# Re-staged loads and re-ordered prologue across engines, with weight rounding and the arctanh chain moved to GpSimd and the hidden-loop scale step split in three

A Trainium2 kernel in raw Bass, reviewed for correctness before it was run.

## The reference

~~~python
import numpy as np
import jax
import jax.numpy as jnp
def _softmax(x, axis=-1):
    return jax.nn.softmax(x, axis=axis)
def _gelu(x):
    return jax.nn.gelu(x, approximate=True)
def _silu(x):
    return jax.nn.silu(x)
def _sigmoid(x):
    return jax.nn.sigmoid(x)
def _layernorm(x, axis=-1, eps=1e-05):
    m = jnp.mean(x, axis=axis, keepdims=True)
    v = jnp.var(x, axis=axis, keepdims=True)
    return (x - m) / jnp.sqrt(v + eps)
def _scatter_add(tgt, idx, src, axis=0):
    return tgt.at[idx].add(src)
def _segment_sum(src, seg, n):
    return jax.ops.segment_sum(src, seg, n)
kernel_name = 'mk_adaln_ffn_d1_seqx_r8_ff8b64'
def setup_inputs(seed: int=0):
    np.random.seed(seed)
    _w = jnp.asarray
    def _rec_inputs():
        import jax
        import jax.numpy as jnp
        _rk = jax.random.key(seed)
        x = -7.109e-05 + 0.9999 * jax.random.normal(jax.random.fold_in(_rk, 1), (32, 32, 256), jnp.float32)
        _lenS = 32 - jax.random.randint(jax.random.fold_in(_rk, 7), (32,), 0, max(1, 32 // 4) + 1, jnp.int32)
        _lenS2 = 32 - jax.random.randint(jax.random.fold_in(_rk, 8), (32,), 0, max(1, 32 // 4) + 1, jnp.int32)
        itok_B_1_198 = jax.random.randint(jax.random.fold_in(_rk, 11), (32,), 1, 199, jnp.int32)
        return (x, itok_B_1_198)
    x, itok_B_1_198 = _rec_inputs()
    def _L0_cond_setup():
        import jax, jax.numpy as jnp
        import numpy as np
        B, C, T = (128, 32, 256)
        S, D = (200, 32)
        key = jax.random.key(seed)
        k1, k2, k3 = jax.random.split(key, 3)
        x = jax.random.normal(k1, (B, C, T), dtype=jnp.float32)
        conditions = jax.random.randint(k2, (B,), 0, S, dtype=jnp.int64)
        weights = jax.random.normal(k3, (S, C, D), dtype=jnp.float32) / jnp.sqrt(jnp.float32(C))
        return {'x': x, 'conditions': conditions, 'weights': weights}
    _L0_cond_all = _L0_cond_setup()
    _L0_cond_in = {k: v for k, v in _L0_cond_all.items() if k in ('weights',)}
    del _L0_cond_all
    def _L0_ffn_setup():
        import jax, jax.numpy as jnp
        import numpy as np
        EPS = 1e-08
        def _rmsnorm(x, g):
            return g * (x * jax.lax.rsqrt(jnp.mean(x * x, axis=-1, keepdims=True) + EPS))
        def _act_quant(x):
            scale = 127.0 / jnp.clip(jnp.max(jnp.abs(x), axis=-1, keepdims=True), 0.0001, None)
            y = jnp.clip(jnp.round(x * scale), -128, 127) / scale
            return x + jax.lax.stop_gradient(y - x)
        def _ternary_quant(w):
            s = jnp.mean(jnp.abs(w))
            wq = jnp.round(jnp.tanh(w / (s + EPS))) * jnp.arctanh(s)
            return w + jax.lax.stop_gradient(wq - w)
        def _linear_bit(x, w, g):
            xq = _act_quant(_rmsnorm(x, g))
            wq = _ternary_quant(w)
            return jnp.einsum('bsd,od->bso', xq, wq)
        key = jax.random.key(seed)
        k = jax.random.split(key, 4)
        B, S, D, H = (4, 256, 256, 1024)
        std_up = float(np.sqrt(2.0 / (D + H)))
        std_dn = float(np.sqrt(2.0 / (H + D)))
        return {'x': jax.random.normal(k[0], (B, S, D), dtype=jnp.float32), 'w1': jax.random.normal(k[1], (H, D), dtype=jnp.float32) * std_up, 'g1': jnp.ones((D,), dtype=jnp.float32), 'w2': jax.random.normal(k[2], (H, D), dtype=jnp.float32) * std_up, 'g2': jnp.ones((D,), dtype=jnp.float32), 'w3': jax.random.normal(k[3], (D, H), dtype=jnp.float32) * std_dn, 'g3': jnp.ones((H,), dtype=jnp.float32)}
    _L0_ffn_all = _L0_ffn_setup()
    _L0_ffn_in = {k: v for k, v in _L0_ffn_all.items() if k in ('w1', 'g1', 'w2', 'g2', 'w3', 'g3')}
    del _L0_ffn_all
    return {'x': x, 'itok_B_1_198': itok_B_1_198, 'L0_cond_weights': _L0_cond_in['weights'], 'L0_ffn_w1': _L0_ffn_in['w1'], 'L0_ffn_g1': _L0_ffn_in['g1'], 'L0_ffn_w2': _L0_ffn_in['w2'], 'L0_ffn_g2': _L0_ffn_in['g2'], 'L0_ffn_w3': _L0_ffn_in['w3'], 'L0_ffn_g3': _L0_ffn_in['g3']}
def reference(x, itok_B_1_198, L0_cond_weights, L0_ffn_w1, L0_ffn_g1, L0_ffn_w2, L0_ffn_g2, L0_ffn_w3, L0_ffn_g3):
    import jax
    import jax.numpy as jnp
    def _L0_cond_ref(x, conditions, weights):
        import jax, jax.numpy as jnp
        import numpy as np
        B, C, T = (128, 32, 256)
        S, D = (200, 32)
        w = weights[conditions]
        return jnp.einsum('bct,bcd->bdt', x, w)
    def _L0_ffn_ref(x, w1, g1, w2, g2, w3, g3):
        import jax, jax.numpy as jnp
        import numpy as np
        EPS = 1e-08
        def _rmsnorm(x, g):
            return g * (x * jax.lax.rsqrt(jnp.mean(x * x, axis=-1, keepdims=True) + EPS))
        def _act_quant(x):
            scale = 127.0 / jnp.clip(jnp.max(jnp.abs(x), axis=-1, keepdims=True), 0.0001, None)
            y = jnp.clip(jnp.round(x * scale), -128, 127) / scale
            return x + jax.lax.stop_gradient(y - x)
        def _ternary_quant(w):
            s = jnp.mean(jnp.abs(w))
            wq = jnp.round(jnp.tanh(w / (s + EPS))) * jnp.arctanh(s)
            return w + jax.lax.stop_gradient(wq - w)
        def _linear_bit(x, w, g):
            xq = _act_quant(_rmsnorm(x, g))
            wq = _ternary_quant(w)
            return jnp.einsum('bsd,od->bso', xq, wq)
        swish = jax.nn.silu(_linear_bit(x, w1, g1))
        x_v = _linear_bit(x, w2, g2)
        h = swish * x_v
        return _linear_bit(h, w3, g3)
    x = x + _L0_ffn_ref(_L0_cond_ref(x, itok_B_1_198, L0_cond_weights), L0_ffn_w1, L0_ffn_g1, L0_ffn_w2, L0_ffn_g2, L0_ffn_w3, L0_ffn_g3)
    return x
_drawn_inputs = setup_inputs
def setup_inputs(seed=0):
    import zlib
    import numpy as np
    out = dict(_drawn_inputs(seed))
    spreads = {'L0_ffn_g1': (1.0, 0.2), 'L0_ffn_g2': (1.0, 0.2), 'L0_ffn_g3': (1.0, 0.2)}
    factors = {}
    for name, (base, spread) in spreads.items():
        noise = np.random.default_rng([zlib.crc32(name.encode()), seed]).standard_normal(out[name].shape)
        drawn = base * np.exp(spread * noise) if base else spread * noise
        out[name] = jnp.asarray(drawn.astype(out[name].dtype))
    for name, factor in factors.items():
        out[name] = (out[name] * factor).astype(out[name].dtype)
    return out
~~~

## The kernel before

This version passed the check below.

~~~python
import concourse.bass as bass
from concourse import mybir
from contextlib import ExitStack
FP32 = mybir.dt.float32
BF16 = mybir.dt.bfloat16
FP16 = mybir.dt.float16
INT32 = mybir.dt.int32
UINT32 = mybir.dt.uint32
ALU = mybir.AluOpType
ACT = mybir.ActivationFunctionType
AX = mybir.AxisListType
P = 128
BATCH, CHAN, FEAT = 32, 32, 256
HID = 1024
TOKENS = BATCH * CHAN
TILES = TOKENS // P
PAIRS = TILES // 2
PER_TILE = P // CHAN
KD = FEAT // P
KH = HID // P
HALF = HID // 2
EPS = 1e-8
QMAX = 127.0
FLOOR = 1e-4
FLOOR_STEP = FLOOR / QMAX
OFFSET = 1536.0
ROUNDER = float(2 ** 23 + 0x6600)
def adaln_ffn(nc, x, cond, cond_w, w1, g1, w2, g2, w3, g3, out):
    ctx = ExitStack()
    with ctx:
        def sb(name, shape, dt=FP32):
            return ctx.enter_context(nc.sbuf_tensor(name, shape, dt))
        def sem(name):
            return ctx.enter_context(nc.semaphore(name))
        def low_half(ap):
            return ap.bitcast(FP16).rearrange("p (n two) -> p n two", two=2)[:, :, 0]
        x_sb = sb("x_sb", [P, TILES, FEAT])
        w_sb = [sb("w1_sb", [P, KH, FEAT]), sb("w2_sb", [P, KH, FEAT]), sb("w3_sb", [P, KD, HID])]
        cond_i = sb("cond_i", [PER_TILE, TILES], INT32)
        ident = sb("ident", [P, P], FP16)
        ones = sb("ones", [P, P])
        group32 = sb("group32", [PER_TILE, P])
        part_i = sb("part_i", [P, 1], INT32)
        chan_i = sb("chan_i", [P, 1], INT32)
        rounder = sb("rounder", [P, 1])
        neg_offset = sb("neg_offset", [P, 1])
        roots = sb("roots", [P, 2, 2])
        cond_f = sb("cond_f", [PER_TILE, TILES])
        row_idx = sb("row_idx", [P, TILES], INT32)
        cw_rows = sb("cw_rows", [P, TILES, CHAN])
        cw_diag = sb("cw_diag", [P, TILES, P])
        g12 = sb("g12", [P, 2, FEAT])
        g3_all = sb("g3_all", [P, HID])
        abs_junk = sb("abs_junk", [P, 6, HID], BF16)
        abs_sum = sb("abs_sum", [P, 6])
        mean_abs = sb("mean_abs", [P, 3])
        inv_mean = sb("inv_mean", [P, 3])
        w_t = [sb("w1_t", [P, KD, HID], BF16), sb("w2_t", [P, KD, HID], BF16), sb("w3_t", [P, KH, FEAT], BF16)]
        lg = sb("lg", [P, 10, 3])
        atanh = sb("atanh", [P, 3])
        x_sq_junk = sb("x_sq_junk", [P, TILES, FEAT], BF16)
        h_sq_junk = sb("h_sq_junk", [P, 2, HID], BF16)
        xg = sb("xg", [P, 2, 2, 2, FEAT])
        xr = sb("xr", [P, 2, 2, 2, FEAT])
        x_ss = sb("x_ss", [P, PAIRS, 2])
        x_base = sb("x_base", [P, PAIRS, 2, 2])
        x_root = sb("x_root", [P, PAIRS, 2, 2])
        x_peak = sb("x_peak", [P, PAIRS, 2, 2])
        x_step = sb("x_step", [P, PAIRS, 2, 2])
        x_scale = sb("x_scale", [P, PAIRS, 2, 2])
        x_deq0 = sb("x_deq0", [P, PAIRS, 2, 2])
        x_deq = sb("x_deq", [P, 2, PAIRS, 2])
        xq_t = sb("xq_t", [P, 2, KD, TOKENS], BF16)
        gate = sb("gate", [P, 2, HID])
        hid = sb("hid", [P, 2, HID])
        hg = sb("hg", [P, 2, HID])
        hr = sb("hr", [P, 2, HID])
        hq_t = sb("hq_t", [P, 2, KH, P], BF16)
        h_ss = sb("h_ss", [P, 2])
        h_base = sb("h_base", [P, 2, 2])
        h_root = sb("h_root", [P, 2, 2])
        h_peak = sb("h_peak", [P, 2])
        h_step = sb("h_step", [P, 2])
        h_scale = sb("h_scale", [P, 2])
        h_deq0 = sb("h_deq0", [P, 2])
        h_deq = sb("h_deq", [P, 2])
        a_ps = ctx.enter_context(nc.psum_tensor("a_ps", [P, HID], FP32))
        v_ps = ctx.enter_context(nc.psum_tensor("v_ps", [P, HID], FP32))
        t_ps = [ctx.enter_context(nc.psum_tensor(f"t_ps{i}", [P, HID], FP16)) for i in range(2)]
        y_ps = [ctx.enter_context(nc.psum_tensor(f"y_ps{i}", [P, HALF], FP32)) for i in range(2)]
        xc_ps = [a_ps[:, i * HALF:(i + 1) * HALF].rearrange("p (t f) -> p t f", t=2) for i in range(2)]
        xt_ps = [v_ps[:, i * HALF:(i + 1) * HALF].bitcast(FP16) for i in range(2)]
        idx_ps = y_ps[1][:, 0:TILES]
        tot_ps = [y_ps[1][:, 16:17], y_ps[0][:, 16:17], y_ps[1][:, 18:19]]
        cond_in, g12_in, g3_in = sem("cond_in"), sem("g12_in"), sem("g3_in")
        w_in = [[sem(f"w{m + 1}_in{h}") for h in range(2)] for m in range(3)]
        x_in = [sem(f"x_in{p}") for p in range(PAIRS)]
        cw_in = [sem(f"cw_in{p}") for p in range(PAIRS)]
        stored = sem("stored")
        group_made, part_made, ones_made, ident_made = sem("group_made"), sem("part_made"), sem("ones_made"), sem("ident_made")
        xr_a, wq_a, neg_made = sem("xr_a"), sem("wq_a"), sem("neg_made")
        rounder_made, roots_made, diag_zero = sem("rounder_made"), sem("roots_made"), sem("diag_zero")
        cond_cast, chan_made, idx_summed, idx_ready = sem("cond_cast"), sem("chan_made"), sem("idx_summed"), sem("idx_ready")
        diag_ready = sem("diag_ready")
        abs_a, abs_v, tot_ready, mean_ready, inv_ready = sem("abs_a"), sem("abs_v"), sem("tot_ready"), sem("mean_ready"), sem("inv_ready")
        tanh_done, w_rounded, wt_ready, wq_ready = sem("tanh_done"), sem("w_rounded"), sem("wt_ready"), sem("wq_ready")
        lg_step, log_in, log_done, atanh_ready = sem("lg_step"), sem("log_in"), sem("log_done"), sem("atanh_ready")
        mean_step = sem("mean_step")
        xc_ready, xss_ready, xg_ready, xpeak_ready = sem("xc_ready"), sem("xss_ready"), sem("xg_ready"), sem("xpeak_ready")
        xbase_ready, xroot_ready, xstep_ready, xscale_ready = sem("xbase_ready"), sem("xroot_ready"), sem("xstep_ready"), sem("xscale_ready")
        xr_ready, xt_ready, xq_ready, xdeq0_ready, xdeq_ready = sem("xr_ready"), sem("xt_ready"), sem("xq_ready"), sem("xdeq0_ready"), sem("xdeq_ready")
        a_ready, v_ready, gate_ready, hid_ready = sem("a_ready"), sem("v_ready"), sem("gate_ready"), sem("hid_ready")
        hg_last = sem("hg_last")
        hss_ready, hg_ready, hbase_ready, hroot_ready = sem("hss_ready"), sem("hg_ready"), sem("hbase_ready"), sem("hroot_ready")
        hpeak_ready, hstep_ready, hscale_ready, hdeq0_ready, hdeq_ready = sem("hpeak_ready"), sem("hstep_ready"), sem("hscale_ready"), sem("hdeq0_ready"), sem("hdeq_ready")
        hr_ready, ht_ready, hq_ready, y_ready, out_ready = sem("hr_ready"), sem("ht_ready"), sem("hq_ready"), sem("y_ready"), sem("out_ready")
        block = ctx.enter_context(nc.Block())
        x_rows = x.rearrange("b c f -> (b c) f").rearrange("(t p) f -> p t f", p=P)
        out_rows = out.rearrange("b c f -> (b c) f").rearrange("(t p) f -> p t f", p=P)
        cond_rows = cond_w.rearrange("s c d -> (s c) d")
        w_rows = [w1.rearrange("(j p) d -> p j d", p=P), w2.rearrange("(j p) d -> p j d", p=P),
                  w3.rearrange("(c p) h -> p c h", p=P)]
        n_weights = HID * FEAT
        @block.sync
        def _(sp):
            def load_w(m, h):
                n = w_sb[m].shape[1] // 2
                sp.dma_start(w_sb[m][:, h * n:(h + 1) * n, :], w_rows[m][:, h * n:(h + 1) * n, :]).then_inc(w_in[m][h], 16)
            def load_x(p):
                sp.dma_start(x_sb[:, 2 * p:2 * p + 2, :], x_rows[:, 2 * p:2 * p + 2, :]).then_inc(x_in[p], 16)
            load_w(0, 0)
            load_w(0, 1)
            load_w(1, 0)
            load_w(1, 1)
            for k, g in enumerate((g1, g2)):
                sp.dma_start(g12[:, k, :], g.partition_broadcast(P)).then_inc(g12_in, 16)
            load_x(0)
            load_x(1)
            load_w(2, 0)
            load_w(2, 1)
            load_x(2)
            load_x(3)
            sp.dma_start(g3_all[:], g3.partition_broadcast(P)).then_inc(g3_in, 16)
            for t in range(TILES):
                sp.wait_ge(out_ready, t + 1)
                sp.dma_start(out_rows[:, t, :], x_sb[:, t, :]).then_inc(stored, 16)
            sp.wait_ge(stored, 16 * TILES)
        @block.gpsimd
        def _(pool):
            pool.memset(group32[:], float(CHAN)).then_inc(group_made, 1)
            pool.wait_ge(group_made, 1)
            pool.affine_select(out=group32[:], in_=group32[:], compare_op=ALU.is_ge, fill=0.0, base=0,
                               pattern=[[1, P]], channel_multiplier=-CHAN).then_inc(group_made, 1)
            pool.wait_ge(group_made, 2)
            pool.affine_select(out=group32[:], in_=group32[:], compare_op=ALU.is_ge, fill=0.0, base=CHAN - 1,
                               pattern=[[-1, P]], channel_multiplier=CHAN).then_inc(group_made, 1)
            pool.iota(part_i[:], [[0, 1]], base=0, channel_multiplier=1).then_inc(part_made, 1)
            pool.memset(ones[:], 1.0).then_inc(ones_made, 1)
            pool.memset(ident[:], 0.0).then_inc(ident_made, 1)
            pool.wait_ge(ident_made, 1)
            pool.affine_select(out=ident[:], in_=ident[:], compare_op=ALU.not_equal, fill=1.0, base=0,
                               pattern=[[-1, P]], channel_multiplier=1).then_inc(ident_made, 1)
            pool.memset(rounder[:], ROUNDER).then_inc(rounder_made, 1)
            pool.memset(neg_offset[:], -OFFSET).then_inc(neg_made, 1)
            pool.memset(roots[:, 0, :], 0.5).then_inc(roots_made, 1)
            pool.memset(roots[:, 1, :], -0.5).then_inc(roots_made, 1)
            pool.memset(cw_diag[:], 0.0).then_inc(diag_zero, 1)
            def gather(t):
                pool.indirect_dma_start(cw_rows[:, t, :], None, cond_rows,
                                        bass.IndirectOffsetOnAxis(ap=row_idx[:, t:t + 1].bitcast(UINT32), axis=0)
                                        ).then_inc(cw_in[t // 2], 16)
            def x_roots(p):
                pool.wait_ge(xss_ready, 2 * (p + 1))
                pool.tensor_scalar(x_base[:, p, 0, :], x_ss[:, p, :], FLOOR_STEP ** 2 / FEAT, FLOOR_STEP ** 2 * EPS,
                                   ALU.mult, ALU.add).then_inc(xbase_ready, 1)
                pool.tensor_scalar(x_base[:, p, 1, :], x_ss[:, p, :], 1.0 / FEAT, EPS,
                                   ALU.mult, ALU.add).then_inc(xbase_ready, 1)
                pool.wait_ge(xbase_ready, 2 * (p + 1))
                pool.tensor_tensor(x_root[:, p], x_base[:, p], roots[:], ALU.pow).then_inc(xroot_ready, 1)
            pool.wait_ge(idx_ready, 1)
            for t in range(TILES):
                gather(t)
            pool.wait_ge(roots_made, 2)
            x_roots(0)
            x_roots(1)
            x_roots(2)
            x_roots(3)
            def h_roots(t):
                b = t % 2
                pool.wait_ge(hss_ready, t + 1)
                pool.tensor_scalar(h_base[:, b, 0:1], h_ss[:, b:b + 1], FLOOR_STEP ** 2 / HID, FLOOR_STEP ** 2 * EPS,
                                   ALU.mult, ALU.add).then_inc(hbase_ready, 1)
                pool.tensor_scalar(h_base[:, b, 1:2], h_ss[:, b:b + 1], 1.0 / HID, EPS,
                                   ALU.mult, ALU.add).then_inc(hbase_ready, 1)
                pool.wait_ge(hbase_ready, 2 * (t + 1))
                if t >= 2:
                    pool.wait_ge(hdeq0_ready, t - 1)
                pool.tensor_tensor(h_root[:, b], h_base[:, b], roots[:, :, 0], ALU.pow).then_inc(hroot_ready, 1)
            pool.wait_ge(g3_in, 16)
            for t in range(TILES - 1):
                b = t % 2
                pool.wait_ge(hid_ready, t + 1)
                if t >= 2:
                    pool.wait_ge(hr_ready, t - 1)
                pool.tensor_tensor(hg[:, b], hid[:, b], g3_all[:], ALU.mult).then_inc(hg_ready, 1)
                h_roots(t)
            h_roots(TILES - 1)
        @block.scalar
        def _(act):
            act.dma_start(cond_i[:], cond.rearrange("(t b) -> b t", b=PER_TILE), allow_slow_non_contiguous=True).then_inc(cond_in, 16)
            nc.scalar.preload_act_table_set("silu_and_others")
            def abs_sum_half(m, h):
                n = w_sb[m].shape[1] // 2
                act.wait_ge(w_in[m][h], 16)
                v = w_sb[m][:, h * n:(h + 1) * n, :]
                act.activation(abs_junk[:, 2 * m + h].rearrange("p (a b) -> p a b", a=n), v, ACT.Abs,
                               accum_out=abs_sum[:, 2 * m + h:2 * m + h + 1]).then_inc(abs_a, 1)
            def tanh(m):
                act.wait_ge(inv_ready, m + 1)
                act.activation(w_sb[m][:], w_sb[m][:], ACT.Tanh, scale=inv_mean[:, m:m + 1]).then_inc(tanh_done, 1)
            def x_squares(p):
                act.wait_ge(xc_ready, p + 1)
                for i in range(2):
                    act.activation(x_sq_junk[:, 2 * p + i], xc_ps[p % 2][:, i, :], ACT.Square,
                                   accum_out=x_ss[:, p, i:i + 1]).then_inc(xss_ready, 1)
            def x_round(p):
                act.wait_ge(xscale_ready, p + 1)
                if p >= 2:
                    act.wait_ge(xt_ready, p - 1)
                for i in range(2):
                    act.activation(xr[:, p % 2, 1, i], xg[:, p % 2, 1, i], ACT.Identity, scale=x_scale[:, p, 1, i:i + 1],
                                   bias=rounder[:]).then_inc(xr_a, 1)
            def keep_w_a(m):
                act.wait_ge(wt_ready, 2 * m + 1)
                act.wait_ge(neg_made, 1)
                act.activation(w_t[m][:, :, 0:HALF], t_ps[0][:, :].rearrange("p (k n) -> p k n", k=KD), ACT.Identity,
                               bias=neg_offset[:]).then_inc(wq_a, 1)
            act.wait_ge(rounder_made, 1)
            abs_sum_half(0, 0)
            abs_sum_half(1, 0)
            tanh(0)
            x_squares(0)
            x_round(0)
            tanh(1)
            x_squares(1)
            abs_sum_half(2, 0)
            keep_w_a(0)
            x_round(1)
            x_squares(2)
            tanh(2)
            x_round(2)
            x_squares(3)
            keep_w_a(1)
            x_round(3)
            act.wait_ge(log_in, 1)
            act.activation(lg[:, 8, :], lg[:, 3, :], ACT.Ln).then_inc(log_done, 1)
            nc.scalar.preload_act_table_set("silu_and_others")
            act.wait_ge(xdeq_ready, 1)
            def silu(t):
                act.wait_ge(a_ready, t + 1)
                if t >= 2:
                    act.wait_ge(hid_ready, t - 1)
                act.activation(gate[:, t % 2], a_ps[:], ACT.Silu,
                               scale=x_deq[:, 0, t // 2, t % 2:t % 2 + 1]).then_inc(gate_ready, 1)
            def squares(t):
                act.wait_ge(hid_ready, t + 1)
                if t >= 2:
                    act.wait_ge(hbase_ready, 2 * (t - 1))
                act.activation(h_sq_junk[:, t % 2], hid[:, t % 2], ACT.Square,
                               accum_out=h_ss[:, t % 2:t % 2 + 1]).then_inc(hss_ready, 1)
            def rounding(t):
                act.wait_ge(hscale_ready, t + 1)
                if t >= 2:
                    act.wait_ge(ht_ready, t - 1)
                act.activation(hr[:, t % 2], hg[:, t % 2], ACT.Identity, scale=h_scale[:, t % 2:t % 2 + 1],
                               bias=rounder[:]).then_inc(hr_ready, 1)
            silu(0)
            for t in range(TILES + 1):
                if t < TILES:
                    squares(t)
                if t + 1 < TILES:
                    silu(t + 1)
                if t >= 1:
                    rounding(t - 1)
        @block.vector
        def _(dve):
            dve.wait_ge(part_made, 1)
            dve.tensor_scalar(chan_i[:], part_i[:], CHAN - 1, None, ALU.bitwise_and).then_inc(chan_made, 1)
            dve.wait_ge(cond_in, 16)
            dve.tensor_copy(cond_f[:], cond_i[:]).then_inc(cond_cast, 1)
            dve.wait_ge(chan_made, 1)
            dve.wait_ge(idx_summed, 1)
            dve.tensor_tensor(row_idx[:], idx_ps, chan_i[:].to_broadcast([P, TILES]), ALU.add).then_inc(idx_ready, 1)
            def abs_sum_half(m):
                n = w_sb[m].shape[1] // 2
                dve.wait_ge(w_in[m][1], 16)
                dve.tensor_reduce(abs_sum[:, 2 * m + 1:2 * m + 2], w_sb[m][:, n:, :], AX.XY, ALU.add,
                                  apply_absolute_value=True).then_inc(abs_v, 1)
            def diagonal(p):
                dve.wait_ge(cw_in[p], 32)
                for b in range(PER_TILE):
                    s = slice(b * CHAN, (b + 1) * CHAN)
                    dve.tensor_copy(cw_diag[s, 2 * p:2 * p + 2, s], cw_rows[s, 2 * p:2 * p + 2, :]).then_inc(diag_ready, 1)
            def mean(m):
                dve.wait_ge(tot_ready, m + 1)
                dve.tensor_scalar(mean_abs[:, m:m + 1], tot_ps[m], 1.0 / n_weights, None, ALU.mult).then_inc(mean_ready, 1)
                dve.wait_ge(mean_ready, m + 1)
                dve.tensor_scalar(lg[:, 9, m:m + 1], mean_abs[:, m:m + 1], EPS, None, ALU.add).then_inc(mean_step, 1)
                dve.wait_ge(mean_step, m + 1)
                dve.reciprocal(inv_mean[:, m:m + 1], lg[:, 9, m:m + 1]).then_inc(inv_ready, 1)
            def round_w(m):
                dve.wait_ge(tanh_done, m + 1)
                dve.tensor_scalar(w_sb[m][:], w_sb[m][:], ROUNDER, None, ALU.add).then_inc(w_rounded, 1)
            def keep_w(m, h):
                dve.wait_ge(wt_ready, 2 * m + h + 1)
                src = t_ps[h][:, :]
                if m < 2:
                    dst, src = w_t[m][:, :, h * HALF:(h + 1) * HALF], src.rearrange("p (k n) -> p k n", k=KD)
                else:
                    dst, src = w_t[m][:, h * 4:(h + 1) * 4, :], src.rearrange("p (j n) -> p j n", j=4)
                dve.tensor_scalar(dst, src, -OFFSET, None, ALU.add).then_inc(wq_ready, 1)
            def x_gains(p):
                dve.wait_ge(xss_ready, 2 * (p + 1))
                if p == 0:
                    dve.wait_ge(g12_in, 32)
                if p >= 2:
                    dve.wait_ge(xr_a, 2 * (p - 1))
                for k in range(2):
                    dve.tensor_tensor(xg[:, p % 2, k], xc_ps[p % 2],
                                      g12[:, k, :].unsqueeze(1).to_broadcast([P, 2, FEAT]), ALU.mult).then_inc(xg_ready, 1)
            def x_peak_of(p):
                dve.wait_ge(xg_ready, 2 * (p + 1))
                dve.tensor_reduce(x_peak[:, p], xg[:, p % 2], AX.X, ALU.max,
                                  apply_absolute_value=True).then_inc(xpeak_ready, 1)
            def x_scales(p):
                dve.wait_ge(xpeak_ready, p + 1)
                dve.wait_ge(xroot_ready, p + 1)
                dve.scalar_tensor_tensor(x_step[:, p], x_peak[:, p], 1.0 / QMAX,
                                         x_root[:, p, 0, :].unsqueeze(1).to_broadcast([P, 2, 2]), ALU.mult, ALU.max
                                         ).then_inc(xstep_ready, 1)
                dve.wait_ge(xstep_ready, p + 1)
                dve.reciprocal(x_scale[:, p], x_step[:, p]).then_inc(xscale_ready, 1)
                dve.tensor_tensor(x_deq0[:, p], x_step[:, p],
                                  x_root[:, p, 1, :].unsqueeze(1).to_broadcast([P, 2, 2]), ALU.mult).then_inc(xdeq0_ready, 1)
                dve.wait_ge(xscale_ready, p + 1)
                if p >= 2:
                    dve.wait_ge(xt_ready, p - 1)
                for i in range(2):
                    dve.tensor_scalar(xr[:, p % 2, 0, i], xg[:, p % 2, 0, i], x_scale[:, p, 0, i:i + 1], ROUNDER,
                                      ALU.mult, ALU.add).then_inc(xr_ready, 1)
            def x_keep(p):
                dve.wait_ge(xt_ready, p + 1)
                dve.tensor_scalar(xq_t[:, :, :, 2 * P * p:2 * P * (p + 1)].rearrange("p k c n -> p (k c) n"),
                                  xt_ps[p % 2].rearrange("p (s n) -> p s n", s=2 * KD), -OFFSET, None,
                                  ALU.add).then_inc(xq_ready, 1)
            abs_sum_half(0)
            abs_sum_half(1)
            mean(0)
            dve.wait_ge(diag_zero, 1)
            round_w(0)
            mean(1)
            diagonal(0)
            keep_w(0, 1)
            diagonal(1)
            x_gains(0)
            x_peak_of(0)
            abs_sum_half(2)
            x_scales(0)
            round_w(1)
            x_gains(1)
            x_peak_of(1)
            diagonal(2)
            mean(2)
            x_scales(1)
            x_keep(0)
            x_gains(2)
            x_peak_of(2)
            diagonal(3)
            keep_w(1, 1)
            x_scales(2)
            x_keep(1)
            round_w(2)
            x_gains(3)
            x_peak_of(3)
            x_keep(2)
            x_scales(3)
            n_step = [0]
            def link(ins):
                ins.then_inc(lg_step, 1)
                n_step[0] += 1
                dve.wait_ge(lg_step, n_step[0])
            link(dve.tensor_scalar(lg[:, 0, :], mean_abs[:], -1.0, 1.0, ALU.mult, ALU.add))
            link(dve.reciprocal(lg[:, 1, :], lg[:, 0, :]))
            link(dve.scalar_tensor_tensor(lg[:, 2, :], mean_abs[:], 2.0, lg[:, 1, :], ALU.mult, ALU.mult))
            dve.tensor_scalar(lg[:, 3, :], lg[:, 2, :], 1.0, None, ALU.add).then_inc(log_in, 1)
            dve.wait_ge(log_in, 1)
            link(dve.tensor_scalar(lg[:, 4, :], lg[:, 3, :], -1.0, None, ALU.add))
            link(dve.tensor_tensor(lg[:, 5, :], lg[:, 2, :], lg[:, 4, :], ALU.subtract))
            link(dve.reciprocal(lg[:, 6, :], lg[:, 3, :]))
            link(dve.tensor_tensor(lg[:, 7, :], lg[:, 5, :], lg[:, 6, :], ALU.mult))
            dve.wait_ge(log_done, 1)
            link(dve.tensor_tensor(lg[:, 0, :], lg[:, 8, :], lg[:, 7, :], ALU.add))
            dve.tensor_scalar(atanh[:], lg[:, 0, :], 0.5, None, ALU.mult).then_inc(atanh_ready, 1)
            dve.wait_ge(atanh_ready, 1)
            dve.wait_ge(xdeq0_ready, PAIRS)
            for k in range(2):
                dve.tensor_scalar(x_deq[:, k], x_deq0[:, :, k, :], atanh[:, k:k + 1], None, ALU.mult).then_inc(xdeq_ready, 1)
            dve.wait_ge(xdeq_ready, 2)
            x_keep(3)
            keep_w(2, 0)
            keep_w(2, 1)
            def hidden(t):
                dve.wait_ge(gate_ready, t + 1)
                dve.wait_ge(v_ready, t + 1)
                if t >= 2:
                    dve.wait_ge(hss_ready, t - 1)
                    dve.wait_ge(hg_ready, t - 1)
                dve.scalar_tensor_tensor(hid[:, t % 2], v_ps[:], x_deq[:, 1, t // 2, t % 2:t % 2 + 1], gate[:, t % 2],
                                         ALU.mult, ALU.mult).then_inc(hid_ready, 1)
            def scales(t):
                b = slice(t % 2, t % 2 + 1)
                if t < TILES - 1:
                    dve.wait_ge(hg_ready, t + 1)
                else:
                    dve.wait_ge(hg_last, 1)
                dve.tensor_reduce(h_peak[:, b], hg[:, t % 2], AX.X, ALU.max, apply_absolute_value=True).then_inc(hpeak_ready, 1)
                dve.wait_ge(hpeak_ready, t + 1)
                dve.wait_ge(hroot_ready, t + 1)
                dve.tensor_scalar(h_step[:, b], h_peak[:, b], 1.0 / QMAX, h_root[:, t % 2, 0:1],
                                  ALU.mult, ALU.max).then_inc(hstep_ready, 1)
                dve.wait_ge(hstep_ready, t + 1)
                if t >= 2:
                    dve.wait_ge(hr_ready, t - 1)
                dve.reciprocal(h_scale[:, b], h_step[:, b]).then_inc(hscale_ready, 1)
                dve.tensor_scalar(h_deq0[:, b], h_step[:, b], h_root[:, t % 2, 1:2], atanh[:, 2:3],
                                  ALU.mult, ALU.mult).then_inc(hdeq0_ready, 1)
            def keep_h(t):
                dve.wait_ge(ht_ready, t + 1)
                if t >= 2:
                    dve.wait_ge(y_ready, t - 1)
                dve.tensor_scalar(hq_t[:, t % 2], t_ps[t % 2][:, :].rearrange("p (j n) -> p j n", j=KH), -OFFSET, None,
                                  ALU.add).then_inc(hq_ready, 1)
            def residual(t):
                dve.wait_ge(y_ready, t + 1)
                dve.wait_ge(hdeq0_ready, t + 1)
                dve.scalar_tensor_tensor(x_sb[:, t], y_ps[t % 2][:, 0:FEAT], h_deq0[:, t % 2:t % 2 + 1], x_sb[:, t],
                                         ALU.mult, ALU.add).then_inc(out_ready, 1)
            for t in range(TILES + 3):
                if t < TILES:
                    hidden(t)
                if t == TILES - 1:
                    dve.wait_ge(hid_ready, TILES)
                    dve.wait_ge(hr_ready, TILES - 2)
                    dve.wait_ge(g3_in, 16)
                    dve.tensor_tensor(hg[:, t % 2], hid[:, t % 2], g3_all[:], ALU.mult).then_inc(hg_last, 1)
                if 0 <= t - 3:
                    residual(t - 3)
                if 0 <= t - 1 < TILES:
                    scales(t - 1)
                if 0 <= t - 2 < TILES:
                    keep_h(t - 2)
        @block.tensor
        def _(pe):
            pe.wait_ge(group_made, 3)
            pe.wait_ge(cond_cast, 1)
            pe.matmul(idx_ps, group32[:], cond_f[:], start=True, stop=True).then_inc(idx_summed, 1)
            def condition(p):
                pe.wait_ge(diag_ready, PER_TILE * (p + 1))
                pe.wait_ge(x_in[p], 16)
                if p >= 2:
                    pe.wait_ge(xg_ready, 2 * (p - 1))
                for i in range(2):
                    last = pe.matmul(xc_ps[p % 2][:, i, :], cw_diag[:, 2 * p + i, :], x_sb[:, 2 * p + i, :],
                                     start=True, stop=True)
                last.then_inc(xc_ready, 1)
            def total(m):
                if m == 0:
                    pe.wait_ge(idx_ready, 1)
                    pe.wait_ge(ones_made, 1)
                elif m == 2:
                    pe.wait_ge(mean_ready, 1)
                pe.wait_ge(abs_a, m + 1)
                pe.wait_ge(abs_v, m + 1)
                for h in range(2):
                    last = pe.matmul(tot_ps[m], ones[:], abs_sum[:, 2 * m + h:2 * m + h + 1], start=(h == 0), stop=(h == 1))
                last.then_inc(tot_ready, 1)
            def x_turn(p):
                pe.wait_ge(xr_ready, 2 * (p + 1))
                pe.wait_ge(xr_a, 2 * (p + 1))
                if p >= 2:
                    pe.wait_ge(xq_ready, p - 1)
                for k in range(2):
                    for c in range(KD):
                        for i in range(2):
                            o = ((k * KD + c) * 2 + i) * P
                            last = pe.transpose(xt_ps[p % 2][:, o:o + P], low_half(xr[:, p % 2, k, i, c * P:(c + 1) * P]), ident[:])
                last.then_inc(xt_ready, 1)
            def w_turn(m, h):
                pe.wait_ge(w_rounded, m + 1)
                if m > 0:
                    pe.wait_ge((wq_a, wq_ready)[h], m)
                for i in range(8):
                    if m < 2:
                        c, j = i // 4, i % 4
                        v = w_sb[m][:, 4 * h + j, c * P:(c + 1) * P]
                        o = (c * 4 + j) * P
                    else:
                        j, c = i // 2, i % 2
                        v = w_sb[m][:, c, (4 * h + j) * P:(4 * h + j + 1) * P]
                        o = (j * 2 + c) * P
                    last = pe.transpose(t_ps[h][:, o:o + P], low_half(v), ident[:])
                last.then_inc(wt_ready, 1)
            pe.wait_ge(ident_made, 2)
            total(0)
            total(1)
            w_turn(0, 0)
            w_turn(0, 1)
            condition(0)
            condition(1)
            x_turn(0)
            total(2)
            w_turn(1, 0)
            w_turn(1, 1)
            condition(2)
            x_turn(1)
            condition(3)
            x_turn(2)
            w_turn(2, 0)
            w_turn(2, 1)
            x_turn(3)
            def up(t, which):
                ps = (a_ps, v_ps)[which]
                for c in range(KD):
                    for n in range(2):
                        last = pe.matmul(ps[:, n * HALF:(n + 1) * HALF], xq_t[:, which, c, t * P:(t + 1) * P],
                                         w_t[which][:, c, n * HALF:(n + 1) * HALF], start=(c == 0), stop=(c == KD - 1))
                last.then_inc((a_ready, v_ready)[which], 1)
            def up_a(t):
                if t == 0:
                    pe.wait_ge(wq_a, 1)
                    pe.wait_ge(xq_ready, PAIRS)
                    pe.wait_ge(xg_ready, 2 * PAIRS)
                else:
                    pe.wait_ge(gate_ready, t)
                up(t, 0)
            def up_v(t):
                if t == 0:
                    pe.wait_ge(wq_a, 2)
                    pe.wait_ge(wq_ready, 2)
                else:
                    pe.wait_ge(hid_ready, t)
                up(t, 1)
            def h_turn(t):
                pe.wait_ge(hr_ready, t + 1)
                if t >= 2:
                    pe.wait_ge(hq_ready, t - 1)
                else:
                    pe.wait_ge(wq_ready, 3 + t)
                for j in range(KH):
                    last = pe.transpose(t_ps[t % 2][:, j * P:(j + 1) * P], low_half(hr[:, t % 2, j * P:(j + 1) * P]), ident[:])
                last.then_inc(ht_ready, 1)
            def down(t):
                pe.wait_ge(hq_ready, t + 1)
                if t >= 2:
                    pe.wait_ge(out_ready, t - 1)
                for j in range(KH):
                    last = pe.matmul(y_ps[t % 2][:, 0:FEAT], hq_t[:, t % 2, j, :], w_t[2][:, j, :], start=(j == 0), stop=(j == KH - 1))
                last.then_inc(y_ready, 1)
            up_a(0)
            up_v(0)
            for t in range(TILES + 3):
                if t + 1 < TILES:
                    up_a(t + 1)
                if 0 <= t - 3:
                    down(t - 3)
                if t + 1 < TILES:
                    up_v(t + 1)
                if 0 <= t - 2 < TILES:
                    h_turn(t - 2)
_INS = ["x", "itok_B_1_198", "L0_cond_weights", "L0_ffn_w1", "L0_ffn_g1", "L0_ffn_w2", "L0_ffn_g2", "L0_ffn_w3", "L0_ffn_g3"]
def kernel(**inputs):
    import numpy as np
    import concourse.bacc as bacc
    from concourse.bass_utils import run_bass_kernel_spmd
    nc = bacc.Bacc("TRN2", target_bir_lowering=False, num_devices=1)
    arrays, args = {}, []
    for name in _INS:
        a = np.ascontiguousarray(inputs[name])
        arrays[f"in_{name}"] = a
        args.append(nc.dram_tensor(f"in_{name}", a.shape, mybir.dt.from_np(a.dtype), kind="ExternalInput").ap())
    out = nc.dram_tensor("out", inputs["x"].shape, FP32, kind="ExternalOutput").ap()
    adaln_ffn(nc, *args, out)
    got = run_bass_kernel_spmd(nc, [arrays], core_ids=[0])
    return got.results[0]["out"]
~~~

## The change

The change takes work off VectorE's critical path. The rounding of the second and third weight matrices and the whole arctanh chain, including the two `x_deq` products, move to GpSimd, with `pow` by -1 in place of the reciprocals. SyncE now issues the condition load and paces the other loads with waits so that early operands get the bandwidth, and the PE, ACT and DVE prologues are re-ordered to match. In the hidden loop `scales` becomes `peak_of`, `step_of` and `scale_of`, so that `residual` and `keep_h` fill the gaps between dependent steps.

~~~diff
--- before.py
+++ after.py
@@ -43,8 +43,9 @@
         part_i = sb("part_i", [P, 1], INT32)
         chan_i = sb("chan_i", [P, 1], INT32)
         rounder = sb("rounder", [P, 1])
         neg_offset = sb("neg_offset", [P, 1])
+        minus_one = sb("minus_one", [P, 3])
         roots = sb("roots", [P, 2, 2])
         cond_f = sb("cond_f", [PER_TILE, TILES])
         row_idx = sb("row_idx", [P, TILES], INT32)
         cw_rows = sb("cw_rows", [P, TILES, CHAN])
@@ -54,10 +55,12 @@
         abs_junk = sb("abs_junk", [P, 6, HID], BF16)
         abs_sum = sb("abs_sum", [P, 6])
         mean_abs = sb("mean_abs", [P, 3])
         inv_mean = sb("inv_mean", [P, 3])
+        eps_mean = sb("eps_mean", [P, 3])
         w_t = [sb("w1_t", [P, KD, HID], BF16), sb("w2_t", [P, KD, HID], BF16), sb("w3_t", [P, KH, FEAT], BF16)]
         lg = sb("lg", [P, 10, 3])
+        log_u = sb("log_u", [P, 3])
         atanh = sb("atanh", [P, 3])
         x_sq_junk = sb("x_sq_junk", [P, TILES, FEAT], BF16)
         h_sq_junk = sb("h_sq_junk", [P, 2, HID], BF16)
         xg = sb("xg", [P, 2, 2, 2, FEAT])
@@ -127,20 +130,30 @@
                 n = w_sb[m].shape[1] // 2
                 sp.dma_start(w_sb[m][:, h * n:(h + 1) * n, :], w_rows[m][:, h * n:(h + 1) * n, :]).then_inc(w_in[m][h], 16)
             def load_x(p):
                 sp.dma_start(x_sb[:, 2 * p:2 * p + 2, :], x_rows[:, 2 * p:2 * p + 2, :]).then_inc(x_in[p], 16)
+            sp.dma_start(cond_i[:], cond.rearrange("(t b) -> b t", b=PER_TILE), allow_slow_non_contiguous=True).then_inc(cond_in, 16)
             load_w(0, 0)
             load_w(0, 1)
             load_w(1, 0)
+            sp.wait_ge(w_in[0][0], 16)
             load_w(1, 1)
+            sp.wait_ge(w_in[0][1], 16)
+            load_x(0)
+            sp.wait_ge(w_in[1][0], 16)
             for k, g in enumerate((g1, g2)):
                 sp.dma_start(g12[:, k, :], g.partition_broadcast(P)).then_inc(g12_in, 16)
-            load_x(0)
+            sp.wait_ge(w_in[1][1], 16)
             load_x(1)
+            sp.wait_ge(x_in[0], 16)
             load_w(2, 0)
+            sp.wait_ge(x_in[1], 16)
             load_w(2, 1)
+            sp.wait_ge(w_in[2][0], 16)
             load_x(2)
+            sp.wait_ge(w_in[2][1], 16)
             load_x(3)
+            sp.wait_ge(x_in[2], 16)
             sp.dma_start(g3_all[:], g3.partition_broadcast(P)).then_inc(g3_in, 16)
             for t in range(TILES):
                 sp.wait_ge(out_ready, t + 1)
                 sp.dma_start(out_rows[:, t, :], x_sb[:, t, :]).then_inc(stored, 16)
@@ -163,8 +176,9 @@
             pool.memset(rounder[:], ROUNDER).then_inc(rounder_made, 1)
             pool.memset(neg_offset[:], -OFFSET).then_inc(neg_made, 1)
             pool.memset(roots[:, 0, :], 0.5).then_inc(roots_made, 1)
             pool.memset(roots[:, 1, :], -0.5).then_inc(roots_made, 1)
+            pool.memset(minus_one[:], -1.0).then_inc(roots_made, 1)
             pool.memset(cw_diag[:], 0.0).then_inc(diag_zero, 1)
             def gather(t):
                 pool.indirect_dma_start(cw_rows[:, t, :], None, cond_rows,
                                         bass.IndirectOffsetOnAxis(ap=row_idx[:, t:t + 1].bitcast(UINT32), axis=0)
@@ -179,13 +193,43 @@
                 pool.tensor_tensor(x_root[:, p], x_base[:, p], roots[:], ALU.pow).then_inc(xroot_ready, 1)
             pool.wait_ge(idx_ready, 1)
             for t in range(TILES):
                 gather(t)
-            pool.wait_ge(roots_made, 2)
+            def round_w(m):
+                pool.wait_ge(tanh_done, m + 1)
+                pool.tensor_scalar(w_sb[m][:], w_sb[m][:], 1.0, ROUNDER, ALU.mult, ALU.add).then_inc(w_rounded, 1)
+            def arctanh():
+                n = [0]
+                def link(ins):
+                    ins.then_inc(lg_step, 1)
+                    n[0] += 1
+                    pool.wait_ge(lg_step, n[0])
+                rest, inv_rest, ratio, y, u, u_less, over, inv_u, more, total = (lg[:, i, :] for i in range(10))
+                pool.wait_ge(mean_ready, 3)
+                link(pool.tensor_scalar(rest, mean_abs[:], -1.0, 1.0, ALU.mult, ALU.add))
+                link(pool.tensor_tensor(inv_rest, rest, minus_one[:], ALU.pow))
+                link(pool.tensor_tensor(ratio, mean_abs[:], inv_rest, ALU.mult))
+                link(pool.tensor_scalar(y, ratio, 2.0, 0.0, ALU.mult, ALU.add))
+                link(pool.tensor_scalar(u, ratio, 2.0, 1.0, ALU.mult, ALU.add))
+                link(pool.tensor_scalar(u_less, u, 1.0, -1.0, ALU.mult, ALU.add))
+                link(pool.tensor_tensor(over, y, u_less, ALU.subtract))
+                link(pool.tensor_tensor(inv_u, u, minus_one[:], ALU.pow))
+                link(pool.tensor_tensor(more, over, inv_u, ALU.mult))
+                pool.wait_ge(log_done, 1)
+                link(pool.tensor_tensor(total, log_u[:], more, ALU.add))
+                pool.tensor_scalar(atanh[:], total, 0.5, 0.0, ALU.mult, ALU.add).then_inc(atanh_ready, 1)
+                pool.wait_ge(atanh_ready, 1)
+                pool.wait_ge(xdeq0_ready, PAIRS)
+                for k in range(2):
+                    pool.tensor_scalar(x_deq[:, k], x_deq0[:, :, k, :], atanh[:, k:k + 1], 1.0, ALU.mult, ALU.mult).then_inc(xdeq_ready, 1)
+            pool.wait_ge(roots_made, 3)
             x_roots(0)
             x_roots(1)
+            round_w(1)
             x_roots(2)
             x_roots(3)
+            round_w(2)
+            arctanh()
             def h_roots(t):
                 b = t % 2
                 pool.wait_ge(hss_ready, t + 1)
                 pool.tensor_scalar(h_base[:, b, 0:1], h_ss[:, b:b + 1], FLOOR_STEP ** 2 / HID, FLOOR_STEP ** 2 * EPS,
@@ -206,9 +250,8 @@
                 h_roots(t)
             h_roots(TILES - 1)
         @block.scalar
         def _(act):
-            act.dma_start(cond_i[:], cond.rearrange("(t b) -> b t", b=PER_TILE), allow_slow_non_contiguous=True).then_inc(cond_in, 16)
             nc.scalar.preload_act_table_set("silu_and_others")
             def abs_sum_half(m, h):
                 n = w_sb[m].shape[1] // 2
                 act.wait_ge(w_in[m][h], 16)
@@ -239,24 +282,24 @@
             abs_sum_half(0, 0)
             abs_sum_half(1, 0)
             tanh(0)
             x_squares(0)
-            x_round(0)
             tanh(1)
             x_squares(1)
+            keep_w_a(0)
+            x_round(0)
             abs_sum_half(2, 0)
-            keep_w_a(0)
+            x_squares(2)
             x_round(1)
-            x_squares(2)
             tanh(2)
-            x_round(2)
             x_squares(3)
             keep_w_a(1)
+            x_round(2)
             x_round(3)
-            act.wait_ge(log_in, 1)
-            act.activation(lg[:, 8, :], lg[:, 3, :], ACT.Ln).then_inc(log_done, 1)
+            act.wait_ge(lg_step, 5)
+            act.activation(log_u[:], lg[:, 4, :], ACT.Ln).then_inc(log_done, 1)
             nc.scalar.preload_act_table_set("silu_and_others")
-            act.wait_ge(xdeq_ready, 1)
+            act.wait_ge(xdeq_ready, 2)
             def silu(t):
                 act.wait_ge(a_ready, t + 1)
                 if t >= 2:
                     act.wait_ge(hid_ready, t - 1)
@@ -304,11 +347,11 @@
             def mean(m):
                 dve.wait_ge(tot_ready, m + 1)
                 dve.tensor_scalar(mean_abs[:, m:m + 1], tot_ps[m], 1.0 / n_weights, None, ALU.mult).then_inc(mean_ready, 1)
                 dve.wait_ge(mean_ready, m + 1)
-                dve.tensor_scalar(lg[:, 9, m:m + 1], mean_abs[:, m:m + 1], EPS, None, ALU.add).then_inc(mean_step, 1)
+                dve.tensor_scalar(eps_mean[:, m:m + 1], mean_abs[:, m:m + 1], EPS, None, ALU.add).then_inc(mean_step, 1)
                 dve.wait_ge(mean_step, m + 1)
-                dve.reciprocal(inv_mean[:, m:m + 1], lg[:, 9, m:m + 1]).then_inc(inv_ready, 1)
+                dve.reciprocal(inv_mean[:, m:m + 1], eps_mean[:, m:m + 1]).then_inc(inv_ready, 1)
             def round_w(m):
                 dve.wait_ge(tanh_done, m + 1)
                 dve.tensor_scalar(w_sb[m][:], w_sb[m][:], ROUNDER, None, ALU.add).then_inc(w_rounded, 1)
             def keep_w(m, h):
@@ -356,79 +399,60 @@
             abs_sum_half(0)
             abs_sum_half(1)
             mean(0)
             dve.wait_ge(diag_zero, 1)
+            diagonal(0)
+            mean(1)
             round_w(0)
-            mean(1)
-            diagonal(0)
-            keep_w(0, 1)
             diagonal(1)
             x_gains(0)
             x_peak_of(0)
-            abs_sum_half(2)
+            keep_w(0, 1)
             x_scales(0)
-            round_w(1)
             x_gains(1)
             x_peak_of(1)
-            diagonal(2)
-            mean(2)
+            abs_sum_half(2)
             x_scales(1)
             x_keep(0)
+            diagonal(2)
             x_gains(2)
             x_peak_of(2)
-            diagonal(3)
-            keep_w(1, 1)
+            mean(2)
             x_scales(2)
             x_keep(1)
-            round_w(2)
+            diagonal(3)
             x_gains(3)
             x_peak_of(3)
+            keep_w(1, 1)
+            x_scales(3)
             x_keep(2)
-            x_scales(3)
-            n_step = [0]
-            def link(ins):
-                ins.then_inc(lg_step, 1)
-                n_step[0] += 1
-                dve.wait_ge(lg_step, n_step[0])
-            link(dve.tensor_scalar(lg[:, 0, :], mean_abs[:], -1.0, 1.0, ALU.mult, ALU.add))
-            link(dve.reciprocal(lg[:, 1, :], lg[:, 0, :]))
-            link(dve.scalar_tensor_tensor(lg[:, 2, :], mean_abs[:], 2.0, lg[:, 1, :], ALU.mult, ALU.mult))
-            dve.tensor_scalar(lg[:, 3, :], lg[:, 2, :], 1.0, None, ALU.add).then_inc(log_in, 1)
-            dve.wait_ge(log_in, 1)
-            link(dve.tensor_scalar(lg[:, 4, :], lg[:, 3, :], -1.0, None, ALU.add))
-            link(dve.tensor_tensor(lg[:, 5, :], lg[:, 2, :], lg[:, 4, :], ALU.subtract))
-            link(dve.reciprocal(lg[:, 6, :], lg[:, 3, :]))
-            link(dve.tensor_tensor(lg[:, 7, :], lg[:, 5, :], lg[:, 6, :], ALU.mult))
-            dve.wait_ge(log_done, 1)
-            link(dve.tensor_tensor(lg[:, 0, :], lg[:, 8, :], lg[:, 7, :], ALU.add))
-            dve.tensor_scalar(atanh[:], lg[:, 0, :], 0.5, None, ALU.mult).then_inc(atanh_ready, 1)
-            dve.wait_ge(atanh_ready, 1)
-            dve.wait_ge(xdeq0_ready, PAIRS)
-            for k in range(2):
-                dve.tensor_scalar(x_deq[:, k], x_deq0[:, :, k, :], atanh[:, k:k + 1], None, ALU.mult).then_inc(xdeq_ready, 1)
-            dve.wait_ge(xdeq_ready, 2)
             x_keep(3)
             keep_w(2, 0)
             keep_w(2, 1)
+            dve.wait_ge(xdeq_ready, 2)
             def hidden(t):
                 dve.wait_ge(gate_ready, t + 1)
                 dve.wait_ge(v_ready, t + 1)
                 if t >= 2:
                     dve.wait_ge(hss_ready, t - 1)
                     dve.wait_ge(hg_ready, t - 1)
                 dve.scalar_tensor_tensor(hid[:, t % 2], v_ps[:], x_deq[:, 1, t // 2, t % 2:t % 2 + 1], gate[:, t % 2],
                                          ALU.mult, ALU.mult).then_inc(hid_ready, 1)
-            def scales(t):
+            def peak_of(t):
                 b = slice(t % 2, t % 2 + 1)
                 if t < TILES - 1:
                     dve.wait_ge(hg_ready, t + 1)
                 else:
                     dve.wait_ge(hg_last, 1)
                 dve.tensor_reduce(h_peak[:, b], hg[:, t % 2], AX.X, ALU.max, apply_absolute_value=True).then_inc(hpeak_ready, 1)
+            def step_of(t):
+                b = slice(t % 2, t % 2 + 1)
                 dve.wait_ge(hpeak_ready, t + 1)
                 dve.wait_ge(hroot_ready, t + 1)
                 dve.tensor_scalar(h_step[:, b], h_peak[:, b], 1.0 / QMAX, h_root[:, t % 2, 0:1],
                                   ALU.mult, ALU.max).then_inc(hstep_ready, 1)
+            def scale_of(t):
+                b = slice(t % 2, t % 2 + 1)
                 dve.wait_ge(hstep_ready, t + 1)
                 if t >= 2:
                     dve.wait_ge(hr_ready, t - 1)
                 dve.reciprocal(h_scale[:, b], h_step[:, b]).then_inc(hscale_ready, 1)
@@ -452,14 +476,18 @@
                     dve.wait_ge(hid_ready, TILES)
                     dve.wait_ge(hr_ready, TILES - 2)
                     dve.wait_ge(g3_in, 16)
                     dve.tensor_tensor(hg[:, t % 2], hid[:, t % 2], g3_all[:], ALU.mult).then_inc(hg_last, 1)
+                if 0 <= t - 1 < TILES:
+                    peak_of(t - 1)
                 if 0 <= t - 3:
                     residual(t - 3)
                 if 0 <= t - 1 < TILES:
-                    scales(t - 1)
+                    step_of(t - 1)
                 if 0 <= t - 2 < TILES:
                     keep_h(t - 2)
+                if 0 <= t - 1 < TILES:
+                    scale_of(t - 1)
         @block.tensor
         def _(pe):
             pe.wait_ge(group_made, 3)
             pe.wait_ge(cond_cast, 1)
@@ -511,19 +539,19 @@
                     last = pe.transpose(t_ps[h][:, o:o + P], low_half(v), ident[:])
                 last.then_inc(wt_ready, 1)
             pe.wait_ge(ident_made, 2)
             total(0)
+            condition(0)
             total(1)
             w_turn(0, 0)
             w_turn(0, 1)
-            condition(0)
             condition(1)
             x_turn(0)
+            condition(2)
             total(2)
+            x_turn(1)
             w_turn(1, 0)
             w_turn(1, 1)
-            condition(2)
-            x_turn(1)
             condition(3)
             x_turn(2)
             w_turn(2, 0)
             w_turn(2, 1)
~~~

## The check

The check is the build for the chip, then a run in the instruction-level simulator with its race detector on. The run must end, and the outputs must be finite and agree with the reference within bounds. The ways it can end:

A. it passes
B. a data race: two accesses to the same memory (SBUF, PSUM or DRAM) that nothing orders, a PSUM bank conflict among them
C. a semaphore race: a wait that different increments can meet, or an increment or clear that is not ordered with a wait and can change what the wait sees
D. deadlock or hang: instructions wait on each other for ever, whether the build finds the cycle, the simulator stops, or the run times out
E. NaN or inf turns up in an output or on the way
F. wrong values: finite, but they differ from the reference by more than the check allows
G. a read of memory that was never written or still holds another tile's data, or an access out of bounds
H. the build refuses the kernel: no space, an operand or instruction that the hardware rules do not allow, or a check of the builder such as low-precision accumulation
I. the chip stops the program with an error

## The review, before the run

**Semaphore with two producers (least trust).** `w_rounded` is raised by DVE for m=0 and by Pool for m=1 and 2. If Pool's first increment could precede DVE's, `pe.wait_ge(w_rounded, m + 1)` for m=0 would pass on unrounded data.
- Pool runs `round_w(1)` after `x_roots(1)`, which waits `xss_ready` >= 4.
- That count needs ACT's `x_squares(1)`, hence `xc_ready` >= 2, hence `condition(1)`.
- PE issues `condition(1)` after both `w_turn(0, h)`, which have already waited for `w_rounded` >= 1. Only DVE can supply that increment.
- Likewise `round_w(2)` follows `xss_ready` >= 8 and `condition(3)`, which PE issues after `w_turn(1, 1)`. All three increments are ordered.

**Deadlock in the prologue.** Walked with counts:
- `diagonal(0)` gives `diag_ready` 4. `condition(0)` and `total(1)` follow, then `mean(1)`, `tanh(1)`, `round_w(0)`, `w_turn(0,*)` and `diagonal(1)`, then `condition(1)`.
- `x_scales(0)` needs `xroot_ready` 1 and sets `xscale_ready` 1. `x_round(0)` sets `xr_a` 2, and `x_turn(0)` sets `xt_ready` 1.
- DVE reaches `diagonal(2)` after `abs_sum_half(2)`, `x_scales(1)` and `x_keep(0)`. Then come `condition(2)` and `total(2)`, with `abs_a` and `abs_v` both 3.
- `mean(2)` needs only that `total(2)`. `x_scales(2)` needs `xroot_ready` 3, behind Pool's `round_w(1)` with `tanh_done` 2 already met.
- `x_turn(1)`, `w_turn(1,*)` and `condition(3)` follow, with `wq_a` >= 1, `wq_ready` >= 1 and `xg_ready` >= 4 met.
- `round_w(2)` releases `w_turn(2,*)`. SP's waits name only DMAs it has already issued. No cycle.

**PSUM banks.**
- `xc_ps`: `x_gains` waits `xss_ready`, so ACT and DVE never read one bank together; `condition(p)` waits `xg_ready`.
- `xt_ps`: `x_turn(p)` waits `xq_ready` >= p-1, and `up_a(0)` waits `xq_ready` 4 before `up_v(0)`.
- `t_ps`: `w_turn` waits `wq_a` or `wq_ready` >= m; `h_turn(0)` and `h_turn(1)` wait `wq_ready` 3 and 4.
- `y_ps[1]`: `total(0)` waits `idx_ready`; `total(2)` waits `mean_ready` >= 1.

**Arctanh on Pool.** Every linked step waits on its own `lg_step`. Slot 4 is `u`, written by the fifth link, and ACT waits `lg_step` >= 5 before reading `lg[:, 4, :]`. Later links write slots 5 to 9 only. The Ln result goes to `log_u`, and `eps_mean` no longer shares `lg`. `mean_ready` 3 covers all of `mean_abs`; `xdeq0_ready` 4 covers `x_deq0`. `minus_one` is covered by `roots_made` 3. ACT and DVE both wait `xdeq_ready` 2, which also orders DVE's later use of `atanh[:, 2:3]`.

**SBUF reuse in x.** `xg` waits `xr_a` >= 2(p-1), and DVE's own reads precede `x_keep(p-2)`. `xr` waits `xt_ready` >= p-1 on both writers.

**Hidden loop.** In trip t, `keep_h(t-2)` needs `rounding(t-2)`, which needs `scale_of(t-2)` from trip t-1. Putting `scale_of(t-1)` last closes no cycle.
- `step_of` overwrites `h_step` after `residual` waited on the older `hdeq0_ready`.
- `h_deq0` is rewritten after `residual(t-3)` read that slot.
- `h_scale` waits `hr_ready`.
- At t=7 `hg_last` replaces the missing eighth `hg_ready`; `hr_ready` >= 6 is available after trip 6.

**Numerics and build.** Rounding is still `w*1.0 + ROUNDER` in fp32, with spacing 1 above 2^23. The log formula is unchanged: ln(u) + (y-(u-1))/u. `pow` by -1 may differ from the reciprocal in the last bit, which is harmless. Pool already ran two-op `tensor_scalar` and `pow`. Its operands are all SBUF, as the Trainium skill's PSUM page requires of GpSimd. The new tiles are 12 bytes per partition each.

Every suspicion found is closed by a wait in the code.

A 0.88, B 0.03, C 0.03, D 0.02, E 0.005, F 0.015, G 0.005, H 0.01, I 0.005
Forecast: A.

## The result

The version passed the check.

## Which parts matter

Each of these was run through the same check:

- the change without its part at lines 134 to 188 (from `load_w(1, 1)`) of the kernel before: deadlocked ("DeadlockException: Deadlock detected! / simulate(): machine quiescent with 12 timeline(s) still parked — deadlock: /   core 0 I-144: parked on SemWait { wait: SyncWait { sync_type: semaphore, id: 148, ant_name: Some("xss_ready"), wait_mode: sem_ge_imm, wait_value: Some(8), wait_reg: None }, receive_overhead_ns: 35 }")
- the change without its part at lines 210 to 310 (from `act.dma_start(cond_i[:], cond.rearrange("(t b) -> b t", b=PER_TILE), a`) of the kernel before: failed with a data race ("RaceCondition: Single-core race (core 0) / WRITE(cond_i) without proper synchronization with prior op WRITE(cond_i) that updates cond_in to 16, but this WRITE only waited on cond_in >= 0. Both are SDMA packets (numbered per (queue, engine) ring, over the whole run, in the order their producers registered them): prior is packets on HWDGE queue of SP (qSPDynamicHW) engines 0,1,2,3 (#0 on engine 0); current is packets on HWDGE queue of Activation (qActDynamicHW) engines 0,1,2,3 (#0 on engine 0): different DMA queues, and nothing but a waited semaphore order")
- the change without its part at lines 360 to 412 (from `round_w(0)`) of the kernel before: deadlocked ("DeadlockException: Deadlock detected! / simulate(): machine quiescent with 38 timeline(s) still parked — deadlock: /   core 0 I-139: parked on SemWait { wait: SyncWait { sync_type: semaphore, id: 148, ant_name: Some("xss_ready"), wait_mode: sem_ge_imm, wait_value: Some(2), wait_reg: None }, receive_overhead_ns: 35 }")

## Why

The version passed. The three runs with a part left out show some of the parts of the change that must move together.

**`diagonal(0)` ahead of `mean(1)` on DVE.** The new PE order is `total(0)`, `condition(0)`, `total(1)`. `condition(0)` waits `diag_ready` >= 4, and `total(1)` is the only source of the `tot_ready` 2 that `mean(1)` needs. The new DVE order `diagonal(0)`, `mean(1)`, `round_w(0)` fits that sequence.

With the old DVE order restored, DVE runs `round_w(0)`, `mean(1)`, `diagonal(0)`, while PE has `condition(0)` before `total(1)`. DVE then sits in `mean(1)`, waiting for a `total(1)` that lies behind `condition(0)`. PE sits in `condition(0)`, waiting for a `diagonal(0)` that lies behind `mean(1)`. No `xc_ready` follows, so `x_squares(0)` never runs. The run deadlocked with a wait for `xss_ready` 2 parked, which fits.

**`round_w(1)` and `round_w(2)` on Pool.** DVE drops these calls, so Pool must make them. Without the Pool part, `w_rounded` stays at 1. In PE order `w_turn(1, 0)`, which waits for 2, stands before `condition(3)`. So `xc_ready` never reaches 4 and `x_squares(3)` never runs. The run deadlocked with a wait for `xss_ready` 8 parked. `x_roots(3)` and `x_gains(3)` both wait for 8, and the tool text does not say which it is. That part also held SP's waits, `minus_one` and `arctanh()`, so the run does not test those separately.

**One writer for `cond_i`.** SP now issues this load and ACT no longer does. With the ACT part left out (it also held `mean`'s switch to `eps_mean`), both queues wrote the tile and the run failed with "WRITE(cond_i) without proper synchronization". The old ACT code also waits on `log_in`, which nothing raises in the new version; that run stopped at the race and says nothing about it.

**`w_rounded` raised by two engines.** DVE's increment must come first. `round_w(1)` follows `x_roots(1)`, which waits `xss_ready` >= 4. That needs `condition(1)`, which PE issues after both `w_turn(0, *)`, and those waited for `w_rounded` >= 1.

A slip of one line would lose this. After `x_roots(0)` alone Pool knows of PE only that it got as far as `condition(0)`, and that now precedes `w_turn(0, 0)`. `tanh_done` 2 needs `mean(1)`, which precedes `round_w(0)` on DVE. Pool's increment could then satisfy the wait meant for DVE's (not run).

**Arctanh slots.** The fifth link writes `u` into slot 4. ACT waits `act.wait_ge(lg_step, 5)`, and no later link writes slot 4. The logarithm goes to `log_u`. Left in `lg[:, 8, :]`, it would share a slot with Pool's `more`, which is written before Pool waits for `log_done` (not run). `pool.wait_ge(mean_ready, 3)` covers `mean_abs`, and `dve.wait_ge(xdeq_ready, 2)` orders DVE's later reads of `atanh`.

**SP's waits.** Each of the waits added between the loads names a transfer that SP has already issued, so none can hold SP on its own later work.

**Hidden loop.** `keep_h(t - 2)` needs `scale_of(t - 2)`, which stands one trip earlier. `residual(t - 3)` waits `hdeq0_ready` >= t-2 before `step_of(t - 1)` overwrites the same `h_step` slot. `scale_of(t - 1)` rewrites `h_deq0` only after that `residual`.

**Not settled.** No run isolates the PE re-order, the split of `scales`, SP's pacing or the arctanh move. No figure shows how close the outputs are to the bounds, or whether the change saves time.

## On a chip

The pass leaves open whether `ALU.pow` with -1 and the add of `ROUNDER` give the same bits on GpSimd silicon; nothing shown settles that. It also does not show that moving work to GpSimd pays: the Trainium skill's SBUF page says GpSimd and VectorE share a port pair, and that one can fully block the other.

## The review in hindsight

The forecast was right. The deciding step was the prologue walk: "`diagonal(0)` gives `diag_ready` 4. `condition(0)` and `total(1)` follow, then `mean(1)`". That is the order whose absence deadlocked the run with the old DVE sequence. The review's `w_rounded` chain also holds, and it names Pool as the source of the increments whose loss stopped the run without the Pool part.

There is one real gap. The review never says that `cond_i` has a single writer after its load moved from ACT to SP, although a run shows a race when both loads stay. The line is in the diff, and checking that the old issuer was removed takes one look. On `w_rounded`, the review could also have noted that `x_roots(0)` would no longer be enough, since `condition(0)` moved ahead of `w_turn(0, 0)`.

## What to carry to other kernels

When work moves from one engine to another, check both ends: the old issuer is gone and the new one raises the semaphore that the waits now name. If the old engine still raises that semaphore for other work, check also that the increments of the two are ordered, as with `w_rounded` here. The runs show a race when a load stays in both places and a deadlock when an increment is left in neither. When one engine's queue is re-ordered, walk its new order against every other queue with the counts, because the new PE order deadlocked with the old DVE order.
